# Causal rotary attention between two expert-routed feed-forward layers, with residuals

A Trainium2 kernel in raw Bass, and a series of changes to it. Each change is traced through the code, then its result is given.

The kernel is written with explicit engine queues and semaphores, in blocks for `ffn`, `project`, `attention` and `output_projection`. Each `ffn` scatters the token rows by expert into `sort_dram[r]` and then runs `NS` = 40 tiles of 128 rows through a ring of `LR` = 8 row buffers, writing results back by indirect DMA from gpsimd. `project` takes `NC8` = 8 chunks of 512 tokens through vector `normalise`, tensor `turn` and `products`, scalar copies, and a rotation shared by vector and gpsimd. There `hi`/`mid`/`lo` splitting turns each rotated float32 value into three bf16 parts that sync stores to DRAM. Chunk `g` uses buffer slot `k` equal to `g` modulo 2, and each semaphore from `normed` to `lo_done` counts finished chunks, so a wait for `g - 1` means that chunk `g - 2`, the last user of the slot, is done.

## The inputs

The reference program's inputs, by name, type and shape:

~~~text
L0_attn_x: float32 [4, 1024, 128]
L0_attn_Wq: float32 [128, 128]
L0_attn_Wk: float32 [128, 128]
L0_attn_Wv: float32 [128, 128]
L0_attn_Wo: float32 [128, 128]
L0_ffn_Wr: float32 [128, 8]
L0_ffn_br: float32 [8]
L0_ffn_ln_g: float32 [128]
L0_ffn_ln_b: float32 [128]
L0_ffn_W1: float32 [8, 128, 512]
L0_ffn_b1: float32 [8, 512]
L0_ffn_W2: float32 [8, 512, 128]
L0_ffn_b2: float32 [8, 128]
~~~

## The kernel

This version passes the check below. Parts that the changes do not touch are left out, as marked.

~~~python
from contextlib import ExitStack, contextmanager
import numpy as np
import concourse.bass as bass
from concourse import mybir
F32 = mybir.dt.float32
BF16 = mybir.dt.bfloat16
U32 = mybir.dt.uint32
I32 = mybir.dt.int32
ALU = mybir.AluOpType
ACT = mybir.ActivationFunctionType
AX = mybir.AxisListType
B, S, D = 4, 1024, 128
H, DK = 16, 8
E, F = 8, 512
P = 128
NT = B * S // P
TB = S // P
FB = F // P
NS = NT + E
EPS = 1e-5
SCALE = DK ** -0.5
NEG = -1e30
QH = 4
NST = B * H // QH
RW = QH * DK
KINDS = 3
PR = KINDS * KINDS * DK
MR = KINDS
CH = 512
NCH = S // CH
CB = CH // P
TW = 2 * D + 2
HALF_GATE, NUMBER = 2 * D, 2 * D + 1
W1W, W2W = F + FB, FB * D + D
CLEAR = 4
LR = 8
RING = 3
CONST = {}
# ... lines 39 to 43 left out
CONST_W = _at
# ... lines 45 to 65 left out
def ds(start, size):
    return bass.ds(start, size)
@contextmanager
def steps(eng, start, end, step):
    with eng.Fori(start // step, end // step) as i:
        yield i * step
def wait(eng, sem, value):
    if isinstance(value, int) and value <= 0:
        return
    eng.wait_ge(sem, value)
# ... lines 76 to 84 left out
def build(nc, x, Wp, Wr, br, ln, Wb1, W2, b2, const, out):
    ctx = ExitStack()
    with ctx:
        def sb(name, shape, dt=F32):
            return ctx.enter_context(nc.sbuf_tensor(name, shape, dt))
# ... lines 90 to 112 left out
        def c(name, rows=P):
            return n.cst[0:rows, CONST[name][0]:CONST[name][1]]
        n.q_dram = nc.dram_tensor("q_split", (KINDS * DK, NCH, B * H, CH), BF16, kind="Internal").ap()
        n.k_dram = nc.dram_tensor("k_split", (KINDS * DK, B * H, S), BF16, kind="Internal").ap()
        n.sort_dram = [nc.dram_tensor(f"sorted{r}", (NS * P, TW), F32, kind="Internal").ap() for r in range(2)]
        n.x_dram = nc.dram_tensor("x_after_first", (B * S, D), F32, kind="Internal").ap()
        def sem(name):
            return ctx.enter_context(nc.semaphore(name))
# ... lines 121 to 132 left out
HEAD_W = CONST["cos"][0]
def setup(nc, n):
    with ExitStack() as ctx:
        block = ctx.enter_context(nc.Block())
        def load_x(eng, b):
# ... lines 138 to 140 left out
        def _(sp):
            load_x(sp, 0)
            load_x(sp, 2)
            sp.dma_start(n.cst[:, 0:HEAD_W], n.const[:, 0:HEAD_W]).then_inc(n.table_loaded, 16)
            sp.dma_start(n.w1[:, :, :], n.Wb1).then_inc(n.weights_loaded, 16)
            sp.dma_start(n.cst[:, HEAD_W:], n.const[:, HEAD_W:]).then_inc(n.weights_loaded, 16)
            sp.dma_start(n.wproj[:, :, :], n.Wp).then_inc(n.weights_loaded, 16)
        @block.scalar
        def _(act):
            load_x(act, 1)
            load_x(act, 3)
            act.dma_start(n.wr[:, :], n.Wr).then_inc(n.router_loaded, 16)
            act.dma_start(n.gb[:, :], n.ln).then_inc(n.router_loaded, 16)
            act.dma_start(n.brb[:, :], n.br.partition_broadcast(P)).then_inc(n.router_loaded, 16)
            act.dma_start(n.w2[:, :, FB * D:], n.b2.partition_broadcast(P)).then_inc(n.weights_loaded, 16)
            act.dma_start(n.w2[:, :, 0:FB * D], n.W2).then_inc(n.weights_loaded, 16)
        @block.vector
        def _(dve):
            nc.vector.memset(n.onesb[:, :], 1.0)
            nc.vector.memset(n.blank[:, :, :], 0.0)
LOADS = 5
def first_block_pool(nc, pool, n):
    pool.wait_ge(n.table_loaded, 16)
    nc.gpsimd.tensor_copy(n.tok[:, :, NUMBER].bitcast(U32), n.c("number")).then_inc(n.numbered, 1)
    nc.gpsimd.tensor_copy(n.blank[:, :, NUMBER].bitcast(U32),
                          n.c("pad").to_broadcast([P, CLEAR])).then_inc(n.blank_ready, 1)
    link = Chain(pool, n.ring_init)
    link(nc.gpsimd.tensor_copy(n.maskb[:, :], n.c("mask")))
    for r in range(RING):
        link(nc.gpsimd.memset(n.ks[r][64:PR + MR, :], 1.0))
        link(nc.gpsimd.memset(n.vs[r][:, :, :, DK + 1:], 0.0))
        link(nc.gpsimd.memset(n.vs[r][:, :, :, DK:DK + 1], 1.0))
def write_blanks(sp, n):
    sp.wait_ge(n.blank_ready, 1)
# ... lines 175 to 179 left out
def token_stats(nc, dve, n, stat_done, link, ready):
# ... lines 181 to 186 left out
    even, odd, sq_even, sq_odd = (n.stats[:, :, k] for k in (1, 4, 2, 5))
    link(nc.vector.tensor_tensor(mean, even, odd, ALU.add))
    link(nc.vector.tensor_scalar(mean, mean, 0.5, None, ALU.mult))
    link(nc.vector.tensor_tensor(var, sq_even, sq_odd, ALU.add))
    link(nc.vector.tensor_tensor(even, even, odd, ALU.subtract))
    link(nc.vector.scalar_tensor_tensor(even, even, 0.25, even, ALU.mult, ALU.mult))
    link(nc.vector.scalar_tensor_tensor(var, var, 1.0 / D, even, ALU.mult, ALU.add))
def rsqrt(nc, dve, link, out, var, shifted, root, corr, square_ready, root_ready, turn):
    nc.vector.tensor_scalar(shifted[:, :], var, EPS, None, ALU.add).then_inc(square_ready, 1)
    dve.wait_ge(root_ready, turn)
    link(nc.vector.reciprocal(out[:, :], root[:, :]))
    link(nc.vector.tensor_tensor(corr[:, :], out[:, :], out[:, :], ALU.mult))
    link(nc.vector.tensor_tensor(corr[:, :], corr[:, :], shifted[:, :], ALU.mult))
    link(nc.vector.tensor_scalar(corr[:, :], corr[:, :], -0.5, 1.5, ALU.mult, ALU.add))
    link(nc.vector.tensor_tensor(out[:, :], out[:, :], corr[:, :], ALU.mult))
def root_of(nc, act, root, shifted, square_ready, root_ready, turn):
    act.wait_ge(square_ready, turn)
    nc.scalar.activation(root[:, :], shifted[:, :], ACT.Sqrt).then_inc(root_ready, 1)
def ffn(nc, n, r, target):
    NCHK = NT // 4
    outer = ExitStack()
    with outer:
        def sb(name, shape, dt=F32):
            return outer.enter_context(nc.sbuf_tensor(f"f{r}_{name}", shape, dt))
# ... lines 211 to 221 left out
        with ExitStack() as ctx:
            def sem(name):
                return ctx.enter_context(nc.semaphore(f"f{r}_{name}"))
            psT = [ctx.enter_context(nc.psum_tensor(f"f{r}_psT{i}", [P, 512], F32)) for i in range(2)]
            psL = ctx.enter_context(nc.psum_tensor(f"f{r}_psL", [P, NT, E], F32))
            psR = ctx.enter_context(nc.psum_tensor(f"f{r}_psR", [P, NT, E], F32))
            psC = ctx.enter_context(nc.psum_tensor(f"f{r}_psC", [P, E], F32))
# ... lines 229 to 237 left out
            def _(dve):
# ... lines 239 to 257 left out
                link(nc.vector.tensor_tensor(logit[:, :, :], logit[:, :, :],
                                             n.brb[:, :].unsqueeze(1).to_broadcast([P, NT, E]), ALU.add))
                top, pick = small[4], small[5]
                link(nc.vector.reduce_max(top[:, :], logit[:, :, :], AX.X))
# ... lines 262 to 283 left out
                link(nc.vector.scalar_tensor_tensor(rank[:, :, :],
                                                    first[:, :].unsqueeze(1).to_broadcast([P, NT, E]), float(P),
                                                    psR[:, :, :], ALU.mult, ALU.add))
                link(nc.vector.tensor_tensor(rank[:, :, :], rank[:, :, :], onehot[:, :, :], ALU.mult))
                link(nc.vector.reduce_sum(pick[:, :], rank[:, :, :], AX.X))
                nc.vector.tensor_copy(pos[:, :], pick[:, :]).then_inc(pos_ready, 1)
                link(nc.vector.tensor_tensor(first[:, :], first[:, :], ntile[:, :], ALU.add))
                link(nc.vector.tensor_tensor(te[:, :, :], first[0:1, :].unsqueeze(1).to_broadcast([1, NS, E]),
                                             n.c("tile", 1).unsqueeze(2).to_broadcast([1, NS, E]), ALU.is_le))
# ... lines 293 to 296 left out
            def _(pe):
                def router(g):
                    pe.wait_ge(turned_copied, g + 1)
                    for k in range(4):
                        nc.tensor.matmul(psL[:, 4 * g + k, :], xT[g % 2][:, k * P:(k + 1) * P], n.wr[:, :],
                                         start=True, stop=True).then_inc(logits_done, 1)
                pe.wait_ge(n.table_loaded, 16)
                pe.wait_ge(n.router_loaded, 16 * 3)
                for g in range(NCHK):
                    if g >= 2:
                        pe.wait_ge(turned_copied, g - 1)
                    for k in range(4):
                        pe.wait_ge(normed, 4 * g + k + 1)
                        nc.tensor.transpose(psT[g % 2][:, k * P:(k + 1) * P], n.shared[:, 4 * g + k, :],
                                            n.c("ident")).then_inc(turned, 1)
                    if g >= 1:
                        router(g - 1)
                router(NCHK - 1)
                pe.wait_ge(tables_rounded, 1)
                pe.wait_ge(onehot_ready, 1)
                nc.tensor.matmul(psR[:, :, :], n.beforeb[:, :], onehot[:, :, :], start=True, stop=False)
                for k in range(1, NT):
                    last = nc.tensor.matmul(psR[:, k:NT, :], n.onesb[:, :], onehot[:, 0:NT - k, :],
                                            start=False, stop=(k == NT - 1))
                last.then_inc(ranks_done, 1)
                for k in range(NT):
                    last = nc.tensor.matmul(psC[:, :], n.onesb[:, :], onehot[:, k, :],
                                            start=(k == 0), stop=(k == NT - 1))
                last.then_inc(ranks_done, 1)
            @block.scalar
            def _(act):
                act.wait_ge(n.table_loaded, 16)
                nc.scalar.activation(n.identb[:, :], n.c("ident"), ACT.Copy)
                nc.scalar.activation(n.beforeb[:, :], n.c("before"), ACT.Copy).then_inc(tables_rounded, 1)
                for turn in (1, 2):
                    root_of(nc, act, small[4], small[3], square_ready, root_ready, turn)
                for g in range(NCHK):
                    act.wait_ge(turned, 4 * (g + 1))
                    if g >= 2:
                        act.wait_ge(logits_done, 4 * (g - 1))
                    nc.scalar.activation(xT[g % 2][:, :], psT[g % 2][:, :], ACT.Copy).then_inc(turned_copied, 1)
                act.wait_ge(shifted, 1)
                nc.scalar.activation(lg[0][:, :, :], lg[0][:, :, :], ACT.Exp).then_inc(exp_done, 1)
            @block.gpsimd
            def _(pool):
                if r == 0:
                    first_block_pool(nc, pool, n)
                    pool.wait_ge(n.numbered, 1)
                pool.wait_ge(n.blanks_written[r], 16 * (NS // CLEAR))
                pool.wait_ge(pos_ready, 1)
                for t in range(NT):
                    pool.indirect_dma_start(
                        out=n.sort_dram[r][:, :],
                        out_offset=bass.IndirectOffsetOnAxis(ap=pos[:, t:t + 1], axis=0),
                        in_=n.tok[:, t, :], in_offset=None).then_inc(scattered, 16)
                pool.wait_ge(scattered, 16 * NT)
            if r == 0:
                @block.sync
                def _(sp):
                    write_blanks(sp, n)
        with ExitStack() as ctx:
            def sem(name):
                return ctx.enter_context(nc.semaphore(f"g{r}_{name}"))
            def psum(name, width):
                return ctx.enter_context(nc.psum_tensor(f"g{r}_{name}", [P, width], F32))
            def ring(name, count, width):
                return [ctx.enter_context(nc.sbuf_tensor(f"g{r}_{name}{i}", [P, width], F32)) for i in range(count)]
# ... lines 364 to 369 left out
            gate = ctx.enter_context(nc.sbuf_tensor(f"g{r}_gate", [1, 2], F32))
            gate_ready, gated = sem("gate_ready"), sem("gated")
            loaded = [sem(f"loaded{i}") for i in range(LR)]
            y_stored = [sem(f"y_stored{i}") for i in range(LR)]
# ... lines 374 to 377 left out
            def run(eng, step):
                for t in range(-2, LR):
                    step(t, t % LR)
                with steps(eng, LR, NS - LR, LR) as t:
                    for k in range(LR):
                        step(t + k, k)
                for t in range(NS - LR, NS + 3):
                    step(t, t % LR)
            def there(t):
                return not isinstance(t, int) or 0 <= t < NS
# ... lines 388 to 390 left out
            def _(sp):
                def load(t, k):
                    if there(t):
                        wait(sp, y_stored[k], (t - k) * (16 // LR))
                        sp.dma_start(row[k][:, :], n.sort_dram[r][ds(t * P, P), :]).then_inc(loaded[k], 16)
                run(sp, load)
# ... lines 397 to 427 left out
            def _(act):
                def x_copy(t, k):
                    if there(t):
                        act.wait_ge(x_turned, t + 1)
                        wait(act, h_done, t - 1)
                        nc.scalar.activation(xnT[k % 2][:, :], psX[k % 2][:, :], ACT.Identity,
                                             bias=n.gb[:, 1:2], scale=n.gb[:, 0:1]).then_inc(x_ready, 1)
                def relu(t, k):
                    if there(t):
                        act.wait_ge(h_biased, t + 1)
                        wait(act, y_done, t - 1)
                        nc.scalar.activation(hidT[k % 2][:, :], hid[k % 2][:, :], ACT.Relu).then_inc(h_ready, 1)
                def second_weights(t, k):
                    if there(t):
                        e = expert_of(act, t)
                        wait(act, y_biased, t - 3)
                        nc.scalar.activation(w2s[k % 4][:, :], n.w2[:, ds(e, 1), :], ACT.Copy).then_inc(w2_ready, 1)
                def step(t, k):
                    x_copy(t + 1, (k + 1) % LR)
                    relu(t, k)
                    second_weights(t + 1, (k + 1) % LR)
                run(act, step)
            @block.vector
            def _(dve):
                def first_weights(t, k):
                    if there(t):
                        e = expert_of(dve, t)
                        wait(dve, h_done, t - 3)
                        nc.vector.tensor_copy(w1s[k % 4][:, :], n.w1[:, ds(e, 1), :]).then_inc(w1_ready, 1)
                def bias_hidden(t, k):
                    if there(t):
                        dve.wait_ge(h_done, t + 1)
                        wait(dve, h_ready, t - 1)
                        nc.vector.tensor_tensor(
                            hid[k % 2][:, :].rearrange("p (f t) -> p f t", f=FB),
                            psH[k % 2][:, :].rearrange("p (f t) -> p f t", f=FB),
                            w1s[k % 4][:, F:].unsqueeze(2).to_broadcast([P, FB, P]), ALU.add).then_inc(h_biased, 1)
                def weigh(t, k):
                    if there(t):
                        dve.wait_ge(y_done, t + 1)
                        nc.vector.tensor_tensor(yb[k % 2][:, :], psY[k % 2][:, :], w2s[k % 4][:, FB * D:],
                                                ALU.add).then_inc(y_biased, 1)
                def add_x(t, k):
                    if there(t):
                        if not (isinstance(t, int) and t < 4):
                            before = (k - 4) % LR
                            dve.wait_ge(y_stored[before], (t - 4 - before) * (16 // LR) + 16)
                        dve.wait_ge(y_biased, t + 1)
                        nc.vector.scalar_tensor_tensor(ys[k % 4][:, :], yb[k % 2][:, :], row[k][:, HALF_GATE:HALF_GATE + 1],
                                                       row[k][:, 0:D], ALU.mult, ALU.add).then_inc(y_ready, 1)
                def step(t, k):
                    bias_hidden(t, k)
                    weigh(t - 1, (k - 1) % LR)
                    first_weights(t + 2, (k + 2) % LR)
                    add_x(t - 1, (k - 1) % LR)
                run(dve, step)
            @block.gpsimd
            def _(pool):
                def back(t, k):
                    if there(t):
                        wait(pool, gated, t)
                        pool.wait_ge(y_ready, t + 1)
                        nc.gpsimd.tensor_tensor(gate[:, 0:1], gate[:, 1:2], gate[:, 1:2], ALU.add).then_inc(gated, 1)
                        pool.indirect_dma_start(
                            out=target, out_offset=bass.IndirectOffsetOnAxis(
                                ap=row[k][:, NUMBER:NUMBER + 1].bitcast(U32), axis=0),
                            in_=ys[k % 4][:, :], in_offset=None, bounds_check=B * S - 1,
                            oob_is_err=False).then_inc(y_stored[k], 16)
                nc.gpsimd.memset(gate[:, :], 0.0).then_inc(gate_ready, 1)
                pool.wait_ge(gate_ready, 1)
                run(pool, lambda t, k: back(t - 1, (k - 1) % LR))
                for k in range(LR):
                    pool.wait_ge(y_stored[k], 16 * (NS // LR))
def project(nc, n):
    NC8 = B * NCH
    QB = H // QH
    with ExitStack() as ctx:
        def sb(name, shape, dt=F32):
            return ctx.enter_context(nc.sbuf_tensor(f"p_{name}", shape, dt))
        def psum(name):
            return ctx.enter_context(nc.psum_tensor(f"p_{name}", [P, CH], F32))
        def sem(name):
            return ctx.enter_context(nc.semaphore(f"p_{name}"))
        small = [sb(f"small{i}", [P, NT]) for i in range(3)]
        an = [sb(f"an{i}", [P, CB, D]) for i in range(2)]
        anT = [sb(f"anT{i}", [P, CH]) for i in range(2)]
        rot = [[sb(f"rot{i}{k}", [P, CH]) for k in range(2)] for i in range(2)]
        tmp = [[sb(f"tmp{i}{k}", [P, CH]) for k in range(2)] for i in range(2)]
        rest = [[sb(f"rest{i}{k}", [P, CH]) for k in range(2)] for i in range(2)]
        part = [[[sb(f"part{i}{k}{m}", [P, CH], BF16) for m in range(KINDS)] for k in range(2)] for i in range(2)]
        psA, psV = psum("psA"), psum("psV")
        psP = [[psum(f"psP{i}{k}") for k in range(2)] for i in range(2)]
        stat_done, chain, square_ready, root_ready, normed, turned, turned_copied, v_done, v_copied = (
            sem(k) for k in ("stat_done", "chain", "square_ready", "root_ready", "normed", "turned",
                             "turned_copied", "v_done", "v_copied"))
        proj_done, rotated, summed, hi_done, rest_done, mid_done, lo_done = (
            [sem(f"{k}{i}") for i in range(2)] for k in (
                "proj_done", "rotated", "summed", "hi_done", "rest_done", "mid_done", "lo_done"))
        x_back = [sem(f"x_back{b}") for b in range(B)]
        split_stored = [[sem(f"split_stored{i}{k}") for k in range(2)] for i in range(2)]
        block = ctx.enter_context(nc.Block())
        @block.vector
        def _(dve):
            link = Chain(dve, chain)
            token_stats(nc, dve, n, stat_done, link, x_back)
            rsqrt(nc, dve, link, n.rstd, n.var[:, :], *small, square_ready, root_ready, 1)
            def normalise(g, k):
                wait(dve, turned, g - 1)
                for j in range(CB):
                    last = nc.vector.tensor_scalar(an[k][:, j, :], n.tok[:, ds(g * CB + j, 1), 0:D],
                                                   n.mean[:, ds(g * CB + j, 1)], n.rstd[:, ds(g * CB + j, 1)],
                                                   ALU.subtract, ALU.mult)
                last.then_inc(normed, 1)
            def rotate(g, k):
                for i in range(2):
                    dve.wait_ge(proj_done[i], g + 1)
                    wait(dve, lo_done[i], g - 1)
                    nc.vector.tensor_tensor(rot[i][k][:, :], psP[i][0][:, :], n.c("cos")[:, k * CH:(k + 1) * CH],
                                            ALU.mult)
                    nc.vector.tensor_tensor(tmp[i][k][:, :], psP[i][1][:, :], n.c("sin")[:, k * CH:(k + 1) * CH],
                                            ALU.mult).then_inc(rotated[i], 1)
            def subtract_hi(g, k):
                for i in range(2):
                    dve.wait_ge(hi_done[i], g + 1)
                    nc.vector.tensor_tensor(rest[i][k][:, :], rot[i][k][:, :], part[i][k][0][:, :],
                                            ALU.subtract).then_inc(rest_done[i], 1)
            normalise(0, 0)
            normalise(1, 1)
            rotate(0, 0)
            normalise(2, 0)
            rotate(1, 1)
            subtract_hi(0, 0)
            normalise(3, 1)
            with steps(dve, 2, NC8 - 2, 2) as g:
                rotate(g, 0)
                subtract_hi(g - 1, 1)
                normalise(g + 2, 0)
                rotate(g + 1, 1)
                subtract_hi(g, 0)
                normalise(g + 3, 1)
            rotate(NC8 - 2, 0)
            subtract_hi(NC8 - 3, 1)
            rotate(NC8 - 1, 1)
            subtract_hi(NC8 - 2, 0)
            subtract_hi(NC8 - 1, 1)
        @block.tensor
        def _(pe):
            def turn(g, k):
                pe.wait_ge(normed, g + 1)
                wait(pe, turned_copied, g)
                for j in range(CB):
                    last = nc.tensor.transpose(psA[:, j * P:(j + 1) * P], an[k][:, j, :], n.c("ident"))
                last.then_inc(turned, 1)
            def products(g, k):
                pe.wait_ge(turned_copied, g + 1)
                for i in range(2):
                    wait(pe, rotated[i], g)
                    for m in range(2):
                        last = nc.tensor.matmul(psP[i][m][:, :], n.wproj[:, 2 * i + m, :], anT[k][:, :],
                                                start=True, stop=True)
                    last.then_inc(proj_done[i], 1)
                wait(pe, v_copied, g)
                for j in range(CB):
                    last = nc.tensor.matmul(psV[:, j * P:(j + 1) * P], anT[k][:, j * P:(j + 1) * P],
                                            n.wproj[:, 4, :], start=True, stop=True)
                last.then_inc(v_done, 1)
            turn(0, 0)
            turn(1, 1)
            products(0, 0)
            turn(2, 0)
            products(1, 1)
            with steps(pe, 2, NC8 - 2, 2) as g:
                turn(g + 1, 1)
                products(g, 0)
                turn(g + 2, 0)
                products(g + 1, 1)
            turn(NC8 - 1, 1)
            products(NC8 - 2, 0)
            products(NC8 - 1, 1)
        @block.scalar
        def _(act):
            root_of(nc, act, small[1], small[0], square_ready, root_ready, 1)
            def copy_turned(g, k):
                act.wait_ge(turned, g + 1)
                wait(act, v_done, g - 1)
                nc.scalar.activation(anT[k][:, :], psA[:, :], ACT.Copy).then_inc(turned_copied, 1)
            def values_and_hi(g, k):
                act.wait_ge(v_done, g + 1)
                nc.scalar.activation(n.vals[:, ds((g - k) * 2, QB), k * CB:(k + 1) * CB, :],
                                     psV[:, :].rearrange("p (j q r) -> p q j r", j=CB, q=QB),
                                     ACT.Copy).then_inc(v_copied, 1)
                for i in range(2):
                    act.wait_ge(summed[i], g + 1)
                    wait(act, split_stored[i][k], 16 * KINDS // 2 * (g - k))
                    nc.scalar.activation(part[i][k][0][:, :], rot[i][k][:, :], ACT.Copy).then_inc(hi_done[i], 1)
            def mid(g, k):
                for i in range(2):
                    act.wait_ge(rest_done[i], g + 1)
                    nc.scalar.activation(part[i][k][1][:, :], rest[i][k][:, :], ACT.Copy).then_inc(mid_done[i], 1)
            copy_turned(0, 0)
            copy_turned(1, 1)
            values_and_hi(0, 0)
            copy_turned(2, 0)
            values_and_hi(1, 1)
            mid(0, 0)
            with steps(act, 2, NC8 - 2, 2) as g:
                copy_turned(g + 1, 1)
                values_and_hi(g, 0)
                mid(g - 1, 1)
                copy_turned(g + 2, 0)
                values_and_hi(g + 1, 1)
                mid(g, 0)
            copy_turned(NC8 - 1, 1)
            values_and_hi(NC8 - 2, 0)
            mid(NC8 - 3, 1)
            values_and_hi(NC8 - 1, 1)
            mid(NC8 - 2, 0)
            mid(NC8 - 1, 1)
        @block.gpsimd
        def _(pool):
            def add_pairs(g, k):
                for i in range(2):
                    pool.wait_ge(rotated[i], g + 1)
                    nc.gpsimd.tensor_tensor(rot[i][k][:, :], rot[i][k][:, :], tmp[i][k][:, :],
                                            ALU.add).then_inc(summed[i], 1)
            def subtract_mid(g, k):
                for i in range(2):
                    pool.wait_ge(mid_done[i], g + 1)
                    nc.gpsimd.tensor_tensor(part[i][k][2][:, :], rest[i][k][:, :], part[i][k][1][:, :],
                                            ALU.subtract).then_inc(lo_done[i], 1)
            add_pairs(0, 0)
            add_pairs(1, 1)
            with steps(pool, 2, NC8, 2) as g:
                for k in range(2):
                    subtract_mid(g - 2 + k, k)
                    add_pairs(g + k, k)
            subtract_mid(NC8 - 2, 0)
            subtract_mid(NC8 - 1, 1)
        @block.sync
        def _(sp):
            for b in range(B):
                sp.dma_start(n.tok[:, b * TB:(b + 1) * TB, 0:D],
                             n.x_dram[b * S:(b + 1) * S, :].rearrange("(n p) d -> p n d", p=P)).then_inc(x_back[b], 16)
            with steps(sp, 0, NC8, 2) as g:
                for k in range(2):
                    for i in range(2):
                        sp.wait_ge(lo_done[i], g + k + 1)
                        for m in range(KINDS):
                            rows = slice(m * DK, (m + 1) * DK)
                            if i == 0:
                                there = n.q_dram[rows, k, ds(g * (H // 2), H), :]
                            else:
                                there = n.k_dram[rows, ds(g * (H // 2), H), k * CH:(k + 1) * CH]
                            sp.dma_start(there.rearrange("d h t -> h d t"),
                                         part[i][k][m][:, :]).then_inc(split_stored[i][k], 16)
            for i in range(2):
                for k in range(2):
                    sp.wait_ge(split_stored[i][k], 16 * KINDS * NC8 // 2)
def attention(nc, n):
    units = []
# ... lines 688 to 691 left out
    UN = len(units)
    SC = UN * QH
# ... lines 694 to 697 left out
    HALF_TILES = len(tiles)
    tiles += [((h,), i) for i in range(CB, TB) for h in range(QH)]
    MT = len(tiles)
# ... lines 701 to 731 left out
    LAG = 2
    AHEAD = tile_total * tile_cost[0] // 2
    EXTRAS = [(1, "turn_max", 1, True), (3, "turn_out", 1, False), (7, "turn_out", 0, True),
# ... lines 735 to 737 left out
    USES = len(uses(False, False))
    def base(s, first):
        return len(before_loop) if first else len(before_loop) + len(uses(True, False)) + (s - 1) * USES
    PARITY = base(1, False) % 2
# ... lines 742 to 744 left out
    with ExitStack() as ctx:
        def sb(name, shape, dt=F32):
            return ctx.enter_context(nc.sbuf_tensor(f"a_{name}", shape, dt))
        def psum(name, width):
            return ctx.enter_context(nc.psum_tensor(f"a_{name}", [P, width], F32))
        def sem(name):
            return ctx.enter_context(nc.semaphore(f"a_{name}"))
        qs = [sb(f"qs{i}", [PR + MR, QH * S], BF16) for i in range(RING)]
        ks, vs = n.ks, n.vs
        MP = KINDS * QH * CB
# ... lines 755 to 759 left out
        zeros = sb("zeros", [P, QH, CB])
        gate = sb("gate", [1, UN])
        outT = sb("outT", [P, CH])
        recip = [sb(f"recip{i}", [P, CB, QH]) for i in range(NCH)]
# ... lines 764 to 767 left out
        QB = H // QH
# ... lines 769 to 774 left out
        STACK_DMAS = 1 + KINDS * NCH
        block = ctx.enter_context(nc.Block())
        def run(eng, stage):
            stage(0, 0, 0, True, False)
            with eng.Fori(0, (NST - 4) // RING) as i:
                for k in range(1, RING + 1):
                    stage(i * RING + k, k % RING, i + k // RING, False, False)
# ... lines 782 to 784 left out
        def _(sp):
            def load(s, r):
                wait(sp, scored, (s - RING + 1) * SC)
                sp.dma_start(ks[r][0:PR, :], n.k_dram[:, ds(s * QH, QH), :].rearrange("d h t -> d (h t)")
                             .unsqueeze(0).to_broadcast([KINDS, KINDS * DK, QH * S])).then_inc(stack_loaded[r], 16)
                for ch in range(NCH):
                    for kind in range(KINDS):
                        sp.dma_start(qs[r][kind * KINDS * DK:(kind + 1) * KINDS * DK,
                                           ch * QH * CH:(ch + 1) * QH * CH],
                                     n.q_dram[kind * DK:(kind + 1) * DK, ch, ds(s * QH, QH), :]
                                     .rearrange("d h t -> d (h t)").unsqueeze(0)
                                     .to_broadcast([KINDS, DK, QH * CH])).then_inc(stack_loaded[r], 16)
            def load_max(s, r, half):
                sp.wait_ge(maxT_ready, 2 * s + half + 1)
                sp.dma_start(qs[r][PR:PR + MR, half * QH * CH:(half + 1) * QH * CH],
                             maxT[half][:, :]).then_inc(max_loaded[half], 16)
            def stage(s, r, turn, first, last):
                if not first and not last and not (isinstance(s, int) and s + 2 >= NST):
                    load(s + 2, (r + 2) % RING)
                load_max(s, r, 1)
                if not last:
                    load_max(s + 1, (r + 1) % RING, 0)
            load(0, 0)
            load(1, 1)
            load_max(0, 0, 0)
            load(2, 2)
            run(sp, stage)
        @block.tensor
        def _(pe):
            def use(index):
                wait(pe, use_read, index - 1)
            def tile(r, turn, t, index, ps):
                heads, i = tiles[t]
                if t == 0:
                    pe.wait_ge(stack_loaded[r], (turn + 1) * 16 * STACK_DMAS)
                use(index)
                width = (i + 1) * P
# ... lines 822 to 848 left out
            def weigh(s, r, u):
# ... lines 850 to 861 left out
                last.then_inc(pv_done, 1)
            def stage(s, r, turn, first, last):
                b, parity = base(s, first), base(0, True) % 2 if first else PARITY
                k = 0
                for what, arg, arg2 in plan(first, last):
# ... lines 867 to 876 left out
                    if what == "tile":
                        tile((r + 1) % RING, turn + (r + 1) // RING, arg, b + k, ps)
                    elif what == "turn_max":
                        turn_max(s if arg else s + 1, arg, b + k, ps)
# ... lines 881 to 894 left out
        def _(act):
            def exps(s, u):
                ch, j, q0, w = units[u]
                wait(act, pv_done, s * UN + u - 2)
                for h in range(QH):
                    act.wait_ge(scored, s * SC + u * QH + h + 1)
                    nc.scalar.activation(prob[:, u % RING, h, 0:w], psST[(u * QH + h) % 3][:, 0:w], ACT.Exp,
                                         scale=SCALE).then_inc(exp_done, 1)
            def copy_out(s, ch):
                act.wait_ge(pv_done, s * UN + half_end[ch])
                wait(act, out_read, 2 * s + ch)
                nc.scalar.activation(outT[:, :], psO[:, :], ACT.Copy).then_inc(out_copied, 1)
            def stage(s, r, turn, first, last):
                for u in range(UN):
                    if u == 1 and not first:
                        copy_out(s - 1, 1)
                    if u == half_end[0] + 1:
                        copy_out(s, 0)
                    exps(s, u)
            run(act, stage)
            copy_out(NST - 1, 1)
        @block.vector
        def _(dve):
# ... lines 918 to 931 left out
            def copy_max(s, half, index, ps):
# ... lines 933 to 937 left out
                dve.sem_inc(maxT_ready, 1)
            def normalise(s, ch, index, ps):
                dve.wait_ge(use_done, index + 1)
                src = ps[:, 0:CH].rearrange("p (b h c) -> p b h c", b=CB, h=QH)
                nc.vector.reciprocal(recip[ch][:, :, :], src[:, :, :, DK]).then_inc(out_read, 1)
                dve.wait_ge(out_read, 2 * s + ch + 1)
                nc.vector.tensor_tensor(
                    n.shared[:, ds((s // QB) * TB + ch * CB, CB), ds((s % QB) * RW, RW)]
                    .rearrange("p j (h d) -> p j h d", h=QH),
                    src[:, :, :, 0:DK], recip[ch][:, :, :].unsqueeze(3).to_broadcast([P, CB, QH, DK]),
                    ALU.mult).then_inc(use_read, 1)
            def do(s, what, arg, index, ps):
# ... lines 950 to 953 left out
                else:
                    normalise(s - 1 if arg else s, arg, index, ps)
            def stage(s, r, turn, first, last):
                b, parity = base(s, first), base(0, True) % 2 if first else PARITY
                for k, (_, what, arg) in enumerate(uses(first, last)):
# ... lines 959 to 962 left out
            end = base(NST - 1, False) + len(uses(False, True))
            normalise(NST - 1, 1, end, psS[end % 2])
        @block.gpsimd
        def _(pool):
            half_ready = {}
            for what, found in (("first", uses(True, False)), ("middle", uses(False, False))):
                for half, t in ((0, HALF_TILES - 1), (1, MT - 1)):
                    half_ready[what, half] = [k for k, (_, w, a) in enumerate(found) if (w, a) == ("tile", t)][0] + 1
            def split(s, half, count, order):
                pool.wait_ge(use_read, count)
                wait(pool, maxT_ready, 2 * s + half)
                src = rowmax[:, :, half * CB:(half + 1) * CB]
                done = order * 4
                def link(ins, k):
                    ins.then_inc(split_chain, 1)
                    pool.wait_ge(split_chain, done + k)
                zero = zeros[:, :, :]
                link(nc.gpsimd.tensor_tensor(maxpart[:, 0, :, :], zero, src, ALU.subtract), 1)
                link(nc.gpsimd.tensor_tensor(maxrest[0][:, :, :], src, maxpart[:, 0, :, :], ALU.add), 2)
                link(nc.gpsimd.tensor_tensor(maxpart[:, 1, :, :], zero, maxrest[0][:, :, :], ALU.subtract), 3)
                link(nc.gpsimd.tensor_tensor(maxrest[1][:, :, :], maxrest[0][:, :, :], maxpart[:, 1, :, :],
                                             ALU.add), 4)
                nc.gpsimd.tensor_tensor(maxpart[:, 2, :, :], zero, maxrest[1][:, :, :],
                                        ALU.subtract).then_inc(split_done, 1)
            def values(s, r):
                wait(pool, pv_done, (s - RING + 1) * UN + 1)
                nc.gpsimd.tensor_copy(vs[r][:, :, :, 0:DK],
                                      n.vals[:, ds(s, 1), :, :].rearrange("p s j (h d) -> p (s j) h d", h=QH)
                                      ).then_inc(v_ready, 1)
            def mask(s, u):
                pool.wait_ge(exp_done, s * SC + (u + 1) * QH)
                part = prob[:, u % RING, :, 0:P]
                nc.gpsimd.tensor_tensor(gate[:, u:u + 1], zeros[0:1, 0, 0:1], zeros[0:1, 0, 1:2], ALU.add)
                nc.gpsimd.affine_select(out=part, in_=part, compare_op=ALU.is_ge, fill=0.0, base=0,
                                        pattern=[[0, QH], [1, P]], channel_multiplier=-1).then_inc(masked, 1)
            def stage(s, r, turn, first, last):
                for u in diagonal:
                    if u == half_end[0] + CB:
                        if not last:
                            split(s + 1, 0, base(s, first) + half_ready["first" if first else "middle", 0],
                                  2 * s + 2)
                            values(s + 1, (r + 1) % RING)
                    mask(s, u)
                if not last:
                    split(s + 1, 1, base(s, first) + half_ready["first" if first else "middle", 1], 2 * s + 3)
            pool.wait_ge(cleared, 1)
            nc.gpsimd.tensor_copy(vs[0][:, :, :, 0:DK],
                                  n.vals[:, 0, :, :].rearrange("p j (h d) -> p j h d", h=QH)).then_inc(v_ready, 1)
            split(0, 0, HALF_TILES, 0)
            split(0, 1, len(before_loop), 1)
            run(pool, stage)
def output_projection(nc, n):
    QB = H // QH
    G = NT // CB
    with ExitStack() as ctx:
        oT = [ctx.enter_context(nc.sbuf_tensor(f"o_T{i}", [P, CH], F32)) for i in range(2)]
        psT = [ctx.enter_context(nc.psum_tensor(f"o_psT{i}", [P, CH], F32)) for i in range(2)]
        psY = [ctx.enter_context(nc.psum_tensor(f"o_psY{i}", [P, CH], F32)) for i in range(2)]
        turned, turned_copied, projected, added = (ctx.enter_context(nc.semaphore(f"o_{k}")) for k in (
# ... lines 1022 to 1024 left out
        def _(pe):
            def product(g):
                pe.wait_ge(turned_copied, g + 1)
                wait(pe, added, g - 1)
                for j in range(CB):
                    last = nc.tensor.matmul(psY[g % 2][:, j * P:(j + 1) * P], oT[g % 2][:, j * P:(j + 1) * P],
                                            n.wproj[:, 5, :], start=True, stop=True)
                last.then_inc(projected, 1)
            for g in range(G):
                wait(pe, turned_copied, g - 1)
                for j in range(CB):
                    last = nc.tensor.transpose(psT[g % 2][:, j * P:(j + 1) * P],
                                               n.shared[:, g * CB + j, :], n.c("ident"))
                last.then_inc(turned, 1)
                if g >= 1:
                    product(g - 1)
            product(G - 1)
        @block.scalar
        def _(act):
            for g in range(G):
                act.wait_ge(turned, g + 1)
                wait(act, projected, g - 1)
                nc.scalar.activation(oT[g % 2][:, :], psT[g % 2][:, :], ACT.Copy).then_inc(turned_copied, 1)
        @block.vector
        def _(dve):
            for g in range(G):
                dve.wait_ge(projected, g + 1)
                part = n.tok[:, g * CB:(g + 1) * CB, 0:D]
                nc.vector.tensor_tensor(part, part, psY[g % 2][:, :].rearrange("p (j d) -> p j d", j=CB),
                                        ALU.add).then_inc(added, 1)
_OUT = (B, S, D)
def kernel(**inputs):
    import concourse.bacc as bacc
    from concourse.bass_utils import run_bass_kernel_spmd
    def arr(name):
# ... lines 1060 to 1074 left out
    args = {k: nc.dram_tensor(f"in_{k}", a.shape, mybir.dt.from_np(a.dtype), kind="ExternalInput").ap()
            for k, a in arrays.items()}
    out = nc.dram_tensor("out_x", _OUT, F32, kind="ExternalOutput").ap()
# ... lines 1078 to 1081 left out
~~~

## The check

Each version is built for the chip and then run in the instruction-level simulator with its race detector on. The run must end, and the outputs must be finite and agree with the reference within bounds. A version can fail by a data race (a PSUM bank conflict among them), a semaphore race, a deadlock, NaN or inf, wrong values, a read of memory that it has not written, or a refusal by the build. The simulator fills memory that was never written with NaN and refuses most reads of bytes that still belong to an earlier tile.

## Change 1, to the kernel above

~~~diff
--- before.py
+++ after.py
@@ -485,9 +485,8 @@
             def _(pool):
                 def back(t, k):
                     if there(t):
-                        wait(pool, gated, t)
                         pool.wait_ge(y_ready, t + 1)
-                        nc.gpsimd.tensor_tensor(gate[:, 0:1], gate[:, 1:2], gate[:, 1:2], ALU.add).then_inc(gated, 1)
+                        nc.gpsimd.tensor_tensor(gate[:, 0:1], gate[:, 1:2], gate[:, 1:2], ALU.add)
                         pool.indirect_dma_start(
                             out=target, out_offset=bass.IndirectOffsetOnAxis(
                                 ap=row[k][:, NUMBER:NUMBER + 1].bitcast(U32), axis=0),
~~~

The change removes from `back` the wait on `gated` and the increment of it, leaving the `gate` addition between the `y_ready` wait and the indirect DMA. Two things are to be checked: whether successive writes of `gate[:, 0:1]` by gpsimd are ordered without `gated`, and whether the indirect DMA still reads `ys[k % 4]` only after `add_x` has written it.

`gate` is `[1, 2]`, and every `back(t)` writes `gate[:, 0:1]`. The addition now carries no `then_inc`. The only wait between the additions of `back(0)` and `back(1)` is `pool.wait_ge(y_ready, t + 1)`, which counts `add_x` on vector; `add_x(1)` skips the `y_stored` wait because `t < 4`. `gate_ready` covers the memset alone.

The Trainium skill's page "GPSIMD Engine Reference" says that consecutive Pool instructions are not a barrier between Q7 cores, and the race detector does not take queue order as showing the first write finished. The two writes of one element are unordered at `t` = 1, which the race detector refuses. A chip would not be harmed: one partition belongs to one Q7 core, both sums are 0.0, and nothing reads column 0.

`add_x(t)` writes `ys[k % 4]` and makes increment `t + 1` of `y_ready`. The wait for that count still precedes the indirect DMA on the gpsimd queue, so this place holds. The race at `gate` remains.

Verdict: it fails with a data race.

Result: the version failed with a data race.

~~~text
RaceCondition: Single-core race (core 0)
WRITE(g0_gate) without proper synchronization with prior op WRITE(g0_gate) which is Pool instruction #51, but this WRITE is only synchronized with Pool instructions through #49.
Prior Instruction I-2465 :  PL TensorTensor wait:S[g0_y_ready]>=1 out=[dt.float32@g0_gate_set:[[2, 1], [1, 1]]] in=[dt.float32@g0_gate_set+1:[[2, 1], [1, 1]], dt.float32@g0_gate_set+1:[[2, 1], [1, 1]]] op=AluOpType.add 
Current Instruction I-2470 :  PL TensorTensor wait:S[g0_y_ready]>=2 out=[dt.float32@g0_gate_set:[[2, 1], [1, 1]]] in=[dt.float32@g0_gate_set+1:[[2, 1], [1, 1]], dt.float32@g0_gate_set+1:[[2, 1], [1, 1]]] op=AluOpType.add 
~~~

## Change 2, to the kernel above

~~~diff
--- before.py
+++ after.py
@@ -549,22 +549,23 @@
             def subtract_hi(g, k):
                 for i in range(2):
                     dve.wait_ge(hi_done[i], g + 1)
+                    wait(dve, lo_done[i], g - 1)
                     nc.vector.tensor_tensor(rest[i][k][:, :], rot[i][k][:, :], part[i][k][0][:, :],
                                             ALU.subtract).then_inc(rest_done[i], 1)
             normalise(0, 0)
             normalise(1, 1)
+            normalise(2, 0)
             rotate(0, 0)
-            normalise(2, 0)
+            normalise(3, 1)
             rotate(1, 1)
             subtract_hi(0, 0)
-            normalise(3, 1)
             with steps(dve, 2, NC8 - 2, 2) as g:
+                normalise(g + 2, 0)
                 rotate(g, 0)
                 subtract_hi(g - 1, 1)
-                normalise(g + 2, 0)
+                normalise(g + 3, 1)
                 rotate(g + 1, 1)
                 subtract_hi(g, 0)
-                normalise(g + 3, 1)
             rotate(NC8 - 2, 0)
             subtract_hi(NC8 - 3, 1)
             rotate(NC8 - 1, 1)
@@ -594,15 +595,11 @@
             turn(0, 0)
             turn(1, 1)
             products(0, 0)
-            turn(2, 0)
-            products(1, 1)
-            with steps(pe, 2, NC8 - 2, 2) as g:
-                turn(g + 1, 1)
-                products(g, 0)
+            with steps(pe, 0, NC8 - 2, 2) as g:
                 turn(g + 2, 0)
                 products(g + 1, 1)
-            turn(NC8 - 1, 1)
-            products(NC8 - 2, 0)
+                turn(g + 3, 1)
+                products(g + 2, 0)
             products(NC8 - 1, 1)
         @block.scalar
         def _(act):
@@ -611,11 +608,12 @@
                 act.wait_ge(turned, g + 1)
                 wait(act, v_done, g - 1)
                 nc.scalar.activation(anT[k][:, :], psA[:, :], ACT.Copy).then_inc(turned_copied, 1)
-            def values_and_hi(g, k):
+            def values(g, k):
                 act.wait_ge(v_done, g + 1)
                 nc.scalar.activation(n.vals[:, ds((g - k) * 2, QB), k * CB:(k + 1) * CB, :],
                                      psV[:, :].rearrange("p (j q r) -> p q j r", j=CB, q=QB),
                                      ACT.Copy).then_inc(v_copied, 1)
+            def hi(g, k):
                 for i in range(2):
                     act.wait_ge(summed[i], g + 1)
                     wait(act, split_stored[i][k], 16 * KINDS // 2 * (g - k))
@@ -626,22 +624,28 @@
                     nc.scalar.activation(part[i][k][1][:, :], rest[i][k][:, :], ACT.Copy).then_inc(mid_done[i], 1)
             copy_turned(0, 0)
             copy_turned(1, 1)
-            values_and_hi(0, 0)
+            values(0, 0)
             copy_turned(2, 0)
-            values_and_hi(1, 1)
+            hi(0, 0)
+            values(1, 1)
+            copy_turned(3, 1)
             mid(0, 0)
+            hi(1, 1)
             with steps(act, 2, NC8 - 2, 2) as g:
-                copy_turned(g + 1, 1)
-                values_and_hi(g, 0)
+                values(g, 0)
+                copy_turned(g + 2, 0)
                 mid(g - 1, 1)
-                copy_turned(g + 2, 0)
-                values_and_hi(g + 1, 1)
+                hi(g, 0)
+                values(g + 1, 1)
+                copy_turned(g + 3, 1)
                 mid(g, 0)
-            copy_turned(NC8 - 1, 1)
-            values_and_hi(NC8 - 2, 0)
+                hi(g + 1, 1)
+            values(NC8 - 2, 0)
             mid(NC8 - 3, 1)
-            values_and_hi(NC8 - 1, 1)
+            hi(NC8 - 2, 0)
+            values(NC8 - 1, 1)
             mid(NC8 - 2, 0)
+            hi(NC8 - 1, 1)
             mid(NC8 - 1, 1)
         @block.gpsimd
         def _(pool):
~~~

The change splits `values_and_hi` into `values` and `hi`, reorders the scalar and vector calls, starts the tensor engine's loop at 0, and adds a `lo_done` wait to `subtract_hi`. Two things are to be checked: whether the new call orders leave no cycle among the waits of `normalise`, `copy_turned`, `hi`, `mid` and `subtract_hi`, and whether the tensor loop calls `turn` and `products` once per chunk with the right `k`.

Take trip `g` of the vector and scalar loops. `values(g, 0)` needs `products(g, 0)`, whose `rotated` and `v_copied` counts, `g`, come from chunk `g - 1`. `copy_turned(g + 2, 0)` needs a `turn` fed by `normalise(g + 2, 0)`, vector's first call of the trip. `mid(g - 1, 1)` needs `subtract_hi(g - 1, 1)`, which needs `hi(g - 1, 1)`, issued before the trip. `hi(g, 0)` needs `add_pairs`, fed by `rotate(g, 0)`, ahead of that subtraction.

In the second half, `normalise(g + 3, 1)` precedes `rotate(g + 1, 1)`, and `subtract_hi(g, 0)` needs `hi(g, 0)`, already issued ahead of `mid(g, 0)`. The added `lo_done` count `g - 1` is the one `rotate` of that chunk waited for earlier on vector. It comes from `subtract_mid` of chunk `g - 2`, whose `mid` scalar calls before anything that needs `rotate` of chunk `g`. Each wait points to an earlier call, so no cycle forms.

`NC8` is 8, so the tensor loop runs `g` = 0, 2, 4: `turn` 2 to 7 and `products` 1 to 6. The outside calls add `turn` 0, 1 and `products` 0, 7. Even chunks get `k` 0, odd ones 1.

Verdict: it passes the check.

Result: the version passed the check.

## Change 3, on top of change 2

~~~diff
--- before.py
+++ after.py
@@ -541,7 +541,7 @@
             def rotate(g, k):
                 for i in range(2):
                     dve.wait_ge(proj_done[i], g + 1)
-                    wait(dve, lo_done[i], g - 1)
+                    wait(dve, rest_done[i], g - 1)
                     nc.vector.tensor_tensor(rot[i][k][:, :], psP[i][0][:, :], n.c("cos")[:, k * CH:(k + 1) * CH],
                                             ALU.mult)
                     nc.vector.tensor_tensor(tmp[i][k][:, :], psP[i][1][:, :], n.c("sin")[:, k * CH:(k + 1) * CH],
~~~

The change makes `rotate` wait for `rest_done[i]` to reach `g - 1`, where it waited for `lo_done[i]` to reach that count. Two things are to be checked: whether that count implies that `add_pairs`, `hi` and `subtract_hi` have finished with the `rot[i][k]` and `tmp[i][k]` being overwritten, and whether `rest[i][k]` stays unwritten until `subtract_mid` has read it.

`rest_done[i]` is incremented once per `subtract_hi`. The Trainium skill's page "PSUM — Partial Sum Buffer" states that the VectorE queue is strict FIFO, so the count `g - 1` means chunks 0 to `g - 2` are subtracted. `subtract_hi` of chunk `g - 2` read `rot[i][k]` after `hi_done[i]` reached `g - 1`. That `hi` read `rot[i][k]` after `summed[i]` reached `g - 1`, which `add_pairs` sets after reading `rot[i][k]` and `tmp[i][k]`. `mid` and `subtract_mid` read only `rest` and `part`, so every user of the two buffers is done.

The wait is on vector's own work, so the producer must come earlier on its queue. `rotate(2, 0)` needs `subtract_hi(0, 0)`, before the loop; `rotate(g + 1, 1)` needs `subtract_hi(g - 1, 1)`, two calls earlier in its trip.

`rest[i][k]` is written only by `subtract_hi`, which keeps `wait(dve, lo_done[i], g - 1)`. `lo_done[i]` rises when `subtract_mid` finishes, and `subtract_mid` waits for `mid_done[i]`. Both readers of chunk `g - 2` are finished before the write.

Verdict: it passes the check.

Result: the version passed the check.
